# A change to a kernel

A Trainium2 kernel in raw Bass. Each change is traced through the code before it is run; then its result is given, and at the end why.

## The inputs

From the reference program:

~~~python
kernel_name = 'mk_sandwich_d1_jaxref_r8_29bc3e'
~~~

The reference program's inputs, by name, type and shape:

~~~text
L0_attn_hidden_states: float32 [2, 1024, 512]
L0_attn_w_in: float32 [1284, 512]
L0_attn_conv_w: float32 [768, 4]
L0_attn_conv_b: float32 [768]
L0_attn_A_log: float32 [4]
L0_attn_D: float32 [4]
L0_attn_dt_bias: float32 [4]
L0_attn_w_out: float32 [512, 512]
L0_attn_ln1_w: float32 [512]
L0_attn_ln2_w: float32 [512]
L0_attn_gate_w: float32 [1792, 512]
L0_attn_up_w: float32 [1792, 512]
L0_attn_down_w: float32 [512, 1792]
L0_ffn_lora_A: float32 [8, 16, 512]
L0_ffn_lora_B: float32 [8, 512, 16]
L0_ffn_W: float32 [512, 512]
L0_ffn_bias: float32 [512]
L0_ffn_lora_weights: float32 [8]
~~~

## The kernel

This version passes the check below. Parts that the changes do not touch are left out, as marked.

~~~python
from contextlib import ExitStack
import concourse.bass as bass
from concourse import mybir
F32 = mybir.dt.float32
F32R = mybir.dt.float32r
ALU = mybir.AluOpType
ACT = mybir.ActivationFunctionType
P = 128
EPS = 1e-5
BATCH, SEQ, D_MODEL = 2, 1024, 512
HEADS, STATE, TAPS = 4, 128, 4
D_INNER = 512
# ... lines 13 to 16 left out
KD = D_MODEL // P
TILES = 4
BT = TILES * P
# ... lines 20 to 24 left out
CONV = 2 + HEADS
IN_GROUPS = [("dt", 2 * D_INNER + 2 * P, 0)] + \
# ... lines 27 to 29 left out
NG = len(IN_GROUPS)
IN_AT = [[9, 10], [0, 1, 2], [3, 4, 5], [6, 7, 8]]
# ... lines 32 to 35 left out
        self.sem = ctx.enter_context(nc.semaphore(name))
        self.per = per
        self.base = SEED if seeded else 0
    def at(self, block, n=None):
        return (block + self.base) * self.per + (self.per if n is None else n)
# ... lines 41 to 50 left out
def state_space_phase(nc, x, w_in, w_out, conv_w, conv_b, a_log, d_skip, dt_bias, ln1, h_scratch):
    with ExitStack() as ctx:
        def sb(name, shape, dt=F32):
            return ctx.enter_context(nc.sbuf_tensor(name, shape, dt))
# ... lines 55 to 60 left out
        wdt = sb("wdt", [P, KD, 2 * HEADS], F32R)
        wo_hi, wo_lo = sb("wo_hi", [P, HEADS, D_MODEL], F32R), sb("wo_lo", [P, HEADS, D_MODEL], F32R)
        xin = sb("xin", [P, TILES, D_MODEL])
        zt_hi, zt_lo = sb("zt_hi", [P, KD, BT], F32R), sb("zt_lo", [P, KD, BT], F32R)
# ... lines 65 to 86 left out
        y32 = sb("y32", [P, HEADS, P])
        y_hi, y_lo = sb("y_hi", [P, HEADS, P], F32R), sb("y_lo", [P, HEADS, P], F32R)
        ident, upper = sb("ident", [P, P]), sb("upper", [P, P])
        after_f, ones_f = xb32[:, 0, :], xb32[:, 1, :]
        after, ones = sb("after", [P, P], F32R), sb("ones", [P, P], F32R)
        ln1_sb, cw_sb, cb_sb = sb("ln1_sb", [P, KD]), sb("cw_sb", [P, CONV, TAPS]), sb("cb_sb", [P, CONV])
        head_sb = sb("head_sb", [P, 3, HEADS])
        neg_a = sb("neg_a", [P, HEADS])
        mhalf = sb("mhalf", [P, TILES])
        bn = sb("bn", [P, TILES, 6])
        mv = sb("mv", [P, TILES, 2])
        lt = sb("lt", [P, 8, TILES])
# ... lines 99 to 105 stand in the diff
        p_in = [psum("p_in0"), psum("p_in1")]
        p_tr, p_d, p_s, p_y, p_st, p_o = (psum(n) for n in ("p_tr", "p_d", "p_s", "p_y", "p_st", "p_o"))
        ln1_in, par_in, wout_in = (sig(n, 1, False) for n in ("ln1_in", "par_in", "wout_in"))
        win_in = [sig(f"win_in{k}", 1, False) for k in range(KD)]
        x_in = sig("x_in", 32, False)
        xr_in = [sig(f"xr_in{u}", 16, False) for u in range(TILES)]
# ... lines 112 to 117 left out
        dve = {n: sig(n, per) for n, per in dict(
            bn_made=TILES, mean_var=TILES, normed=TILES, zt_lo_made=TILES, tap=4 * CONV, hist=1,
            dt_abs=1, dt_step=14, dt_tail=4, dt_ready=1, xb_copied=4, xb_lo_made=4, wd_made=4, xs_made=4,
            t1=4, t2=4, att_made=4, s_lo_made=4, s_updated=4, y_gated=4, y_lo_made=4, xhat=4, h_made=4).items()}
        act = {n: sig(n, per) for n, per in dict(
            zt_hi_made=TILES, in_out=NG, silu_made=CONV, dt_exp=1, dec_made=4, ecs_made=4, c_hi_made=4, b_hi_made=4,
            xb_hi_made=4, att_hi_made=4, cp_hi_made=4, xs_hi_made=4, s_hi_made=4, y_hi_made=4).items()}
        pool = {n: sig(n, per) for n, per in dict(
# ... lines 126 to 135 stand in the diff
            return cxs(i, 2 * BT, HEADS * BT).rearrange("p (h t) -> p h t", h=HEADS)[:, :, u * P:(u + 1) * P]
        def z_of(i, u):
            v = zs[:, bass.ds((i % 2) * ZS, ZS)]
            return v.rearrange("p (h t) -> p h t", h=HEADS)[:, :, u * P:(u + 1) * P]
        def per_head(v):
            return v.rearrange("p (h o) -> p h o", o=1).broadcast_to([P, HEADS, P])
# ... lines 142 to 147 left out
        def _(sp):
            def load_x(i):
                for b in range(BATCH):
                    src = x_blocks[b, bass.ds(i, 1)].rearrange("o p c d -> (o p) c d")
                    sp.dma_start(xin[:, b * CPB:(b + 1) * CPB, :], src).then_inc(x_in.sem, 16)
# ... lines 153 to 176 left out
            def body(i, first, more):
                if more:
                    sp.wait_ge(s["zt_ps"].sem, s["zt_ps"].at(i))
                    load_x(i + 1)
                if not first:
                    for q in range(1, TILES):
                        store_and_load(i - 1, q)
                if more:
# ... lines 185 to 193 left out
            sp.wait_ge(h_out.sem, h_out.at(BLOCKS - 1))
        @block.tensor
        def _(t):
            for v in pe.values():
                v.seed(t)
            def turn(j):
# ... lines 200 to 210 stand in the diff
                    kind, col, _ = IN_GROUPS[g]
# ... lines 212 to 227 stand in the diff
                            for l, r in split_passes(wi_hi, wi_lo, zt_hi, zt_lo):
                                ins = nc.tensor.matmul(bank[:, :], l[:, k, col:col + P], r[:, k, :],
# ... lines 230 to 235 stand in the diff
                nc.tensor.matmul(p_d[:, :], after[:, :], flat(r_hi[:, :, :]), start=True, stop=False)
                nc.tensor.matmul(p_d[:, :], after[:, :], flat(r_lo[:, :, :]), start=False, stop=True).then_inc(s["d_ps"].sem, 1)
                t.wait_ge(s["xb_copied"].sem, s["xb_copied"].at(i, q + 1))
                t.wait_ge(s["xs_made"].sem, s["xs_made"].at(i, q))
                for n in range(2):
                    ins = nc.tensor.transpose(p_tr[:, n * P:(n + 1) * P], xb32[:, n, :], ident[:, :])
                ins.then_inc(s["tr_ps"].sem, 1)
                t.wait_ge(s["c_hi_made"].sem, s["c_hi_made"].at(i, q + 1))
                t.wait_ge(s["c_lo_made"].sem, s["c_lo_made"].at(i, q + 1))
                t.wait_ge(s["b_hi_made"].sem, s["b_hi_made"].at(i, q + 1))
                t.wait_ge(s["b_lo_made"].sem, s["b_lo_made"].at(i, q + 1))
                t.wait_ge(s["t2"].sem, s["t2"].at(i, q))
                for n, (l, r) in enumerate(split_passes(b_hi, b_lo, c_hi, c_lo)):
                    ins = nc.tensor.matmul(p_s[:, :], l[:, :], flat(r[:, :, :]), start=(n == 0), stop=(n == 2))
                ins.then_inc(s["sc_ps"].sem, 1)
                t.wait_ge(s["dec_made"].sem, s["dec_made"].at(i, q + 1))
                nc.tensor.matmul(p_d[:, :], ones[:, :], flat(r_hi[:, :, :]), start=True, stop=False)
                nc.tensor.matmul(p_d[:, :], ones[:, :], flat(r_lo[:, :, :]), start=False, stop=True).then_inc(s["cs_ps"].sem, 1)
            def back(i, q):
                t.wait_ge(s["xs_hi_made"].sem, s["xs_hi_made"].at(i, q + 1))
                t.wait_ge(s["xs_lo_made"].sem, s["xs_lo_made"].at(i, q + 1))
                t.wait_ge(s["s_updated"].sem, s["s_updated"].at(i, q))
                for n, (l, r) in enumerate(split_passes(xb_hi, xb_lo, xs_hi, xs_lo)):
                    ins = nc.tensor.matmul(p_st[:, :], l[:, q % 2, 1, :], flat(r[:, :, :]), start=(n == 0), stop=(n == 2))
                ins.then_inc(s["st_ps"].sem, 1)
                t.wait_ge(s["att_hi_made"].sem, s["att_hi_made"].at(i, q + 1))
                t.wait_ge(s["att_lo_made"].sem, s["att_lo_made"].at(i, q + 1))
                t.wait_ge(s["y_gated"].sem, s["y_gated"].at(i, q))
                for n, (l, r) in enumerate(split_passes(xb_hi, xb_lo, att_hi, att_lo)):
                    nc.tensor.matmul(p_y[:, :], l[:, q % 2, 0, :], flat(r[:, q % 2, :, :]), start=(n == 0), stop=False,
                                     skip_group_check=True)
                t.wait_ge(s["cp_hi_made"].sem, s["cp_hi_made"].at(i, q + 1))
                t.wait_ge(s["cp_lo_made"].sem, s["cp_lo_made"].at(i, q + 1))
                t.wait_ge(s["s_hi_made"].sem, s["s_hi_made"].at(i, q + 1))
                t.wait_ge(s["s_lo_made"].sem, s["s_lo_made"].at(i, q + 1))
                for h in range(HEADS):
                    for n, (l, r) in enumerate(split_passes(s_hi, s_lo, cp_hi, cp_lo)):
                        ins = nc.tensor.matmul(p_y[:, h * P:(h + 1) * P], l[:, q % 2, h, :], r[:, q % 2, h, :], start=False,
                                               stop=(h == HEADS - 1 and n == 2), skip_group_check=True)
                ins.then_inc(s["y_ps"].sem, 1)
            def output(i, q):
                t.wait_ge(wo_lo_made.sem, wo_lo_made.at(0, 1))
                t.wait_ge(s["y_hi_made"].sem, s["y_hi_made"].at(i, q + 1))
                t.wait_ge(s["y_lo_made"].sem, s["y_lo_made"].at(i, q + 1))
                t.wait_ge(s["h_made"].sem, s["h_made"].at(i, q))
                n = 0
                for h in range(HEADS):
                    for l, r in split_passes(y_hi, y_lo, wo_hi, wo_lo):
                        ins = nc.tensor.matmul(p_o[:, :], l[:, h, :], r[:, h, :], start=(n == 0), stop=(n == 3 * HEADS - 1))
                        n += 1
                ins.then_inc(s["o_ps"].sem, 1)
            def body(i, first, more):
                if not first:
                    front(i - 1, 3)
                    back(i - 1, 2)
                    project(i, IN_AT[3])
                    output(i - 1, 2)
                project(i, IN_AT[0][:1])
                if not first:
# ... lines 295 to 306 stand in the diff
                output(i, 0)
                front(i, 2)
                back(i, 1)
                if more:
                    project(i + 1, IN_AT[2])
                output(i, 1)
            t.wait_ge(consts.sem, consts.at(0, 5))
# ... lines 314 to 320 stand in the diff
            body(BLOCKS - 1, False, False)
            front(BLOCKS - 1, 3)
            back(BLOCKS - 1, 2)
            output(BLOCKS - 1, 2)
            back(BLOCKS - 1, 3)
            output(BLOCKS - 1, 3)
        @block.scalar
        def _(a):
            for v in act.values():
                v.seed(a)
            def turn(j):
                for u in range(TILES):
                    a.wait_ge(s["zt_ps"].sem, s["zt_ps"].at(j, u + 1))
# ... lines 334 to 347 stand in the diff
                    else:
                        ins = nc.scalar.activation(zs[:, bass.ds((j % 2) * ZS + n * BT, BT)], p_in[g % 2][:, :], ACT.Silu)
                    ins.then_inc(s["in_out"].sem, 1)
            def dt_exp(j):
                a.wait_ge(s["dt_abs"].sem, s["dt_abs"].at(j))
                nc.scalar.activation(dtt[:, 2, :], dtt[:, 1, :], ACT.Exp, scale=-1.0).then_inc(s["dt_exp"].sem, 1)
            def silu(j, first, count):
                a.wait_ge(s["tap"].sem, s["tap"].at(j, TAPS * (first + count)))
                part = cxs(j, first * BT, count * BT)
                nc.scalar.activation(part, part, ACT.Silu).then_inc(s["silu_made"].sem, count)
            def prepare_b(i, q):
                a.wait_ge(s["sc_ps"].sem, s["sc_ps"].at(i, q))
                a.wait_ge(s["xb_copied"].sem, s["xb_copied"].at(i, q + 1))
                nc.scalar.copy(b_hi[:, :], xb32[:, 1, :]).then_inc(s["b_hi_made"].sem, 1)
            def prepare_c(i, q):
                if q == 0:
                    a.wait_ge(s["silu_made"].sem, s["silu_made"].at(i))
                nc.scalar.copy(c_hi[:, :, :], c_of(i, ORDER[q])).then_inc(s["c_hi_made"].sem, 1)
# ... lines 366 to 368 left out
            def front(i, q):
                b = ORDER[q] // CPB
                a.wait_ge(s["y_ps"].sem, s["y_ps"].at(i, q - 1))
                a.wait_ge(s["s_updated"].sem, s["s_updated"].at(i, q - 1))
                nc.scalar.copy(flat(s_hi[:, q % 2, :, :]), flat(state[:, b, :, :])).then_inc(s["s_hi_made"].sem, 1)
                a.wait_ge(s["d_ps"].sem, s["d_ps"].at(i, q + 1))
                a.wait_ge(s["t1"].sem, s["t1"].at(i, q))
                nc.scalar.activation(flat(dec[:, :, :]), p_d[:, :], ACT.Exp).then_inc(s["dec_made"].sem, 1)
                a.wait_ge(s["tr_ps"].sem, s["tr_ps"].at(i, q + 1))
                nc.scalar.copy(xb_hi[:, q % 2, :, :].rearrange("p n t -> p (n t)"), p_tr[:, 0:2 * P]).then_inc(s["xb_hi_made"].sem, 1)
                a.wait_ge(s["cs_ps"].sem, s["cs_ps"].at(i, q + 1))
                a.wait_ge(s["s_decayed"].sem, s["s_decayed"].at(i, q))
                nc.scalar.activation(flat(ecs[:, :, :]), p_d[:, :], ACT.Exp).then_inc(s["ecs_made"].sem, 1)
            def halves(i, q):
                a.wait_ge(s["xs_made"].sem, s["xs_made"].at(i, q + 1))
                a.wait_ge(s["st_ps"].sem, s["st_ps"].at(i, q))
                nc.scalar.copy(flat(xs_hi[:, :, :]), flat(xs32[:, :, :])).then_inc(s["xs_hi_made"].sem, 1)
                a.wait_ge(s["cp_made"].sem, s["cp_made"].at(i, q + 1))
                nc.scalar.copy(flat(cp_hi[:, q % 2, :, :]), flat(cp32[:, :, :])).then_inc(s["cp_hi_made"].sem, 1)
                a.wait_ge(s["att_made"].sem, s["att_made"].at(i, q + 1))
                nc.scalar.copy(flat(att_hi[:, q % 2, :, :]), flat(att32[:, :, :])).then_inc(s["att_hi_made"].sem, 1)
            def back(i, q):
                a.wait_ge(s["y_gated"].sem, s["y_gated"].at(i, q + 1))
                a.wait_ge(s["o_ps"].sem, s["o_ps"].at(i, q))
                nc.scalar.copy(flat(y_hi[:, :, :]), flat(y32[:, :, :])).then_inc(s["y_hi_made"].sem, 1)
# ... lines 394 to 399 left out
            def body(i, first, more):
                if not first:
                    front(i - 1, 3)
                    halves(i - 1, 3)
                    evacuate(i, IN_AT[3][:1])
                    back(i - 1, 2)
# ... lines 406 to 424 stand in the diff
                    evacuate(i + 1, IN_AT[1][1:])
                front(i, 2)
                halves(i, 2)
                if more:
                    evacuate(i + 1, IN_AT[2][:1])
                back(i, 1)
                prepare(i, 3)
                if more:
                    evacuate(i + 1, IN_AT[2][1:])
            wv = cx[:, 0:KD * D_PROJ].rearrange("p (k n) -> p k n", k=KD)
            def split_w(k):
                a.wait_ge(win_scaled.sem, win_scaled.at(0, k + 1))
                nc.scalar.copy(wi_hi[:, k, :], wv[:, k, 0:NW])
                nc.scalar.copy(wdt[:, k, 0:HEADS], wv[:, k, NW:D_PROJ]).then_inc(wi_hi_made.sem, 1)
            for k in range(KD):
                split_w(k)
            turn(0)
            a.wait_ge(par_in.sem, par_in.at(0, 5 * 16))
            nc.scalar.activation(neg_a[:, :], head_sb[:, 0, :], ACT.Exp).then_inc(neg_a_made.sem, 1)
            evacuate(0, IN_AT[1][:1])
            dt_exp(0)
            evacuate(0, IN_AT[1][1:])
            evacuate(0, IN_AT[2])
            a.wait_ge(wout_in.sem, wout_in.at(0, 16))
            nc.scalar.copy(flat(wo_hi[:, :, :]), zs[:, ZS:ZS + HEADS * D_MODEL]).then_inc(wo_hi_made.sem, 1)
            evacuate(0, IN_AT[3])
# ... lines 451 to 456 left out
            front(last, 3)
            halves(last, 3)
            back(last, 2)
            back(last, 3)
        @block.gpsimd
        def _(g):
            for v in pool.values():
                v.seed(g)
            nc.gpsimd.memset(ident[:, :], 0.0).then_inc(mask_made.sem, 1)
# ... lines 466 to 470 left out
            nc.gpsimd.affine_select(out=ident[:, :], in_=ident[:, :], compare_op=ALU.not_equal, fill=1.0, base=0,
# ... lines 472 to 479 left out
            def norm_scales(j):
# ... lines 481 to 484 left out
                ve, rstd, t1, t2, t3, r1, m1, m2 = (lt[:, n, :] for n in range(8))
# ... lines 486 to 493 left out
                do(nc.gpsimd.tensor_scalar(ve, var, EPS, 1.0, ALU.add, ALU.mult))
# ... lines 495 to 500 left out
                do(nc.gpsimd.tensor_tensor(t2, t1, rstd, ALU.mult))
                do(nc.gpsimd.tensor_scalar(m2, m1, -1.0, 1.0, ALU.mult, ALU.mult))
                after_all()
                do(nc.gpsimd.tensor_scalar(t3, t2, EPS, 1.0, ALU.add, ALU.mult))
# ... lines 505 to 511 left out
            def prepare(i, q):
# ... lines 513 to 516 left out
                g.wait_ge(s["cs_ps"].sem, s["cs_ps"].at(i, q))
# ... lines 518 to 530 left out
            def front(i, q):
                u = ORDER[q]
                g.wait_ge(s["ecs_made"].sem, s["ecs_made"].at(i, q + 1))
                g.wait_ge(s["cp_hi_made"].sem, s["cp_hi_made"].at(i, q))
                waits_apart(g, passed_pool)
                nc.gpsimd.tensor_tensor(cp32[:, :, :], c_of(i, u), ecs[:, :, :], ALU.mult).then_inc(s["cp_made"].sem, 1)
                g.wait_ge(s["xs_hi_made"].sem, s["xs_hi_made"].at(i, q + 1))
                nc.gpsimd.tensor_tensor(flat(xs_lo[:, :, :]), flat(xs32[:, :, :]), flat(xs_hi[:, :, :].bitcast(F32)),
                                        ALU.subtract).then_inc(s["xs_lo_made"].sem, 1)
                g.wait_ge(s["cp_hi_made"].sem, s["cp_hi_made"].at(i, q + 1))
                nc.gpsimd.tensor_tensor(flat(cp_lo[:, q % 2, :, :]), flat(cp32[:, :, :]),
                                        flat(cp_hi[:, q % 2, :, :].bitcast(F32)), ALU.subtract).then_inc(s["cp_lo_made"].sem, 1)
                g.wait_ge(s["att_hi_made"].sem, s["att_hi_made"].at(i, q + 1))
                nc.gpsimd.tensor_tensor(flat(att_lo[:, q % 2, :, :]), flat(att32[:, :, :]),
                                        flat(att_hi[:, q % 2, :, :].bitcast(F32)), ALU.subtract).then_inc(s["att_lo_made"].sem, 1)
                g.wait_ge(s["s_lo_made"].sem, s["s_lo_made"].at(i, q + 1))
                decay = ecs[:, :, P - 1:P].broadcast_to([P, HEADS, P])
                nc.gpsimd.tensor_tensor(state[:, u // CPB, :, :], state[:, u // CPB, :, :], decay, ALU.mult)\
                    .then_inc(s["s_decayed"].sem, 1)
            def body(i, first, more):
                if not first:
                    front(i - 1, 3)
                    prepare(i, 0)
                if more:
                    norm_scales(i + 1)
                front(i, 0)
                prepare(i, 1)
                front(i, 1)
                prepare(i, 2)
                front(i, 2)
# ... lines 561 to 576 left out
            front(BLOCKS - 1, 3)
        @block.vector
        def _(v):
            for e in dve.values():
                e.seed(v)
            def stats(j):
                v.wait_ge(x_in.sem, x_in.at(j))
                v.wait_ge(s["ln_scale"].sem, s["ln_scale"].at(j - 1))
                for u in range(TILES):
                    nc.vector.bn_stats(bn[:, u, :], xin[:, u, :]).then_inc(s["bn_made"].sem, 1)
# ... lines 587 to 590 left out
            def normalise(j):
                v.wait_ge(s["ln_scale"].sem, s["ln_scale"].at(j))
                for u in range(TILES):
                    nc.vector.tensor_scalar(xin[:, u, :], xin[:, u, :], lz[:, 0, u:u + 1], lz[:, 1, u:u + 1],
                                            ALU.mult, ALU.add).then_inc(s["normed"].sem, 1)
            def turn(j):
# ... lines 597 to 603 stand in the diff
                    n = IN_GROUPS[g][2]
                    acc = cxs(j, n * BT, BT).rearrange("p (b t) -> p b t", b=BATCH)
                    v.wait_ge(s["in_out"].sem, s["in_out"].at(j, g + 1))
                    if g == 1:
                        v.wait_ge(s["cp_made"].sem, s["cp_made"].at(j - 2))
                    waits_apart(v, passed_vector)
                    nc.vector.tensor_scalar(acc, raw[:, n, :, 0:CW], cw_sb[:, n, 0:1], cb_sb[:, n:n + 1],
                                            ALU.mult, ALU.add).then_inc(s["tap"].sem, 1)
                    for k in range(1, TAPS):
                        v.wait_ge(s["tap"].sem, s["tap"].at(j, (g - 1) * TAPS + k))
                        waits_apart(v, passed_vector)
                        nc.vector.scalar_tensor_tensor(out=acc, in0=raw[:, n, :, k:k + CW], scalar=cw_sb[:, n, k:k + 1],
                                                       in1=acc, op0=ALU.mult, op1=ALU.add).then_inc(s["tap"].sem, 1)
            def keep_history(j):
                v.wait_ge(s["tap"].sem, s["tap"].at(j))
                nc.vector.tensor_copy(raw[:, :, :, 0:TAPS - 1].rearrange("p n b t -> p (n b) t"),
                                      raw[:, :, :, CW:].rearrange("p n b t -> p (n b) t")).then_inc(s["hist"].sem, 1)
            xd, ax, ed, t3, t4, t5, t6, t7 = (dtt[:, n, :] for n in range(8))
            dt_tail = s["dt_tail"]
            def chain(j, n, ins):
# ... lines 624 to 634 stand in the diff
                v.wait_ge(s["dt_exp"].sem, s["dt_exp"].at(j))
                chain(j, 3, nc.vector.tensor_scalar(t3, ed, 2.0, None, ALU.add))
                chain(j, 4, nc.vector.reciprocal(t4, t3))
                chain(j, 5, nc.vector.tensor_tensor(t5, ed, t4, ALU.mult))
                chain(j, 6, nc.vector.tensor_tensor(t6, t5, t5, ALU.mult))
                terms = [1.0 / (2 * k + 1) for k in range(1, 8)]
                nc.vector.tensor_scalar(t7, t6, terms[-1], None, ALU.mult).then_inc(s["dt_step"].sem, 1)
                n = 7
                for c in reversed(terms[:-1]):
                    v.wait_ge(s["dt_step"].sem, s["dt_step"].at(j, n))
                    nc.vector.scalar_tensor_tensor(out=t7, in0=t7, scalar=c, in1=t6, op0=ALU.add, op1=ALU.mult)\
# ... lines 646 to 648 left out
                nc.vector.scalar_tensor_tensor(out=t7, in0=t7, scalar=1.0, in1=t5, op0=ALU.add, op1=ALU.mult)\
# ... lines 650 to 652 left out
            def dt_write(j):
# ... lines 654 to 657 left out
                nc.vector.scalar_tensor_tensor(out=dtv[:, :], in0=t7, scalar=2.0, in1=t3, op0=ALU.mult, op1=ALU.add)\
# ... lines 659 to 668 left out
            def prepare(i, q):
# ... lines 670 to 672 left out
                v.wait_ge(s["tr_ps"].sem, s["tr_ps"].at(i, q))
# ... lines 674 to 681 left out
            def front(i, q):
                u = ORDER[q]
                v.wait_ge(s["xb_hi_made"].sem, s["xb_hi_made"].at(i, q + 1))
                nc.vector.tensor_tensor(xb_lo[:, q % 2, :, :].rearrange("p n t -> p (n t)"), p_tr[:, 0:2 * P],
# ... lines 686 to 689 left out
                v.wait_ge(s["xs_made"].sem, s["xs_made"].at(i, q))
# ... lines 691 to 694 left out
                nc.vector.tensor_tensor(xs32[:, :, :], over_heads(p_tr[:, 0:P]), per_head(wd[:, :]), ALU.mult)\
                    .then_inc(s["xs_made"].sem, 1)
# ... lines 697 to 701 left out
                v.wait_ge(s["sc_ps"].sem, s["sc_ps"].at(i, q + 1))
                nc.vector.tensor_tensor(flat(att32[:, :, :]), p_s[:, :], flat(att32[:, :, :]), ALU.mult)\
                    .then_inc(s["t2"].sem, 1)
                v.wait_ge(s["t2"].sem, s["t2"].at(i, q + 1))
                for h in range(HEADS):
                    ins = nc.vector.scalar_tensor_tensor(out=att32[:, h, :], in0=ident[:, :], scalar=head_sb[:, 1, h:h + 1],
                                                         in1=att32[:, h, :], op0=ALU.mult, op1=ALU.add)
                ins.then_inc(s["att_made"].sem, 1)
            def back(i, q):
                b = ORDER[q] // CPB
                v.wait_ge(s["st_ps"].sem, s["st_ps"].at(i, q + 1))
                v.wait_ge(s["s_decayed"].sem, s["s_decayed"].at(i, q + 1))
                sv = flat(state[:, b, :, :])
                nc.vector.tensor_tensor(sv, p_st[:, :], sv, ALU.add).then_inc(s["s_updated"].sem, 1)
                v.wait_ge(s["y_ps"].sem, s["y_ps"].at(i, q + 1))
                v.wait_ge(s["y_hi_made"].sem, s["y_hi_made"].at(i, q))
                v.wait_ge(s["y_lo_made"].sem, s["y_lo_made"].at(i, q))
                waits_apart(v, passed_vector)
                j, u = (i, ORDER[q]) if q >= 0 else (i - 1, ORDER[q + TILES])
                nc.vector.tensor_tensor(y32[:, :, :], p_y[:, :].rearrange("p (h t) -> p h t", h=HEADS), z_of(j, u), ALU.mult)\
                    .then_inc(s["y_gated"].sem, 1)
            def low_y(i, q):
                v.wait_ge(s["y_hi_made"].sem, s["y_hi_made"].at(i, q + 1))
                nc.vector.tensor_tensor(flat(y_lo[:, :, :]), flat(y32[:, :, :]), flat(y_hi[:, :, :].bitcast(F32)),
                                        ALU.subtract).then_inc(s["y_lo_made"].sem, 1)
            def output(i, q):
                j, n = (i, q) if q >= 0 else (i - 1, q + TILES)
                u = ORDER[n]
                v.wait_ge(xr_in[u].sem, xr_in[u].at(j))
                waits_apart(v, passed_vector)
                keep = lnk[:, bass.ds(j * 2 * TILES, 2 * TILES)]
                nc.vector.tensor_scalar(xr[:, u, :], xr[:, u, :], keep[:, u:u + 1], keep[:, TILES + u:TILES + u + 1],
                                        ALU.mult, ALU.add).then_inc(s["xhat"].sem, 1)
                v.wait_ge(s["xhat"].sem, s["xhat"].at(i, q + 1))
                v.wait_ge(s["o_ps"].sem, s["o_ps"].at(i, q + 1))
                nc.vector.tensor_tensor(xr[:, u, :], p_o[:, :], xr[:, u, :], ALU.add).then_inc(s["h_made"].sem, 1)
            def rest(i, q, before=2):
                if before:
                    back(i, q - 1)
                if before > 1:
                    output(i, q - 2)
                if before:
                    low_y(i, q - 1)
            def body(i, first, more):
                if not first:
                    take_state(i - 1, 3)
                    front(i - 1, 3)
                    rest(i - 1, 3)
                    dt_write(i)
                    convolve(i, CONV_AT[3][:-1])
                    prepare(i, 0)
                    convolve(i, CONV_AT[3][-1:])
                    keep_history(i)
# ... lines 755 to 771 stand in the diff
                    dt_finish(i + 1)
                    convolve(i + 1, CONV_AT[1])
                take_state(i, 2)
                front(i, 2)
                rest(i, 2)
                prepare(i, 3)
                if more:
# ... lines 779 to 787 left out
            def low_w(k):
# ... lines 789 to 791 left out
                nc.vector.tensor_tensor(wdt[:, k, HEADS:], wv[:, k, NW:D_PROJ], wdt[:, k, 0:HEADS].bitcast(F32), ALU.subtract)\
# ... lines 793 to 798 left out
            normalise(0)
# ... lines 800 to 802 left out
            turn(0)
            v.wait_ge(par_in.sem, par_in.at(0, 5 * 16))
            dt_start(0)
# ... lines 806 to 821 left out
            front(last, 3)
            rest(last, 3)
            back(last, 3)
            output(last, 2)
            low_y(last, 3)
            output(last, 3)
def mlp_phase(nc, x, ln2, gate, up, down, lora_a, lora_b, w_ffn, ffn_bias, lora_coef, h_scratch, out):
    with ExitStack() as ctx:
        def sb(name, shape, dt=F32):
            return ctx.enter_context(nc.sbuf_tensor(name, shape, dt))
# ... lines 832 to 835 left out
        D = D_MODEL
        PIECE = 2
# ... lines 838 to 842 left out
        ZT = KD * BT
        zt_hi, zt_lo = sb("zt2_hi", [P, 2 * ZT], F32R), sb("zt2_lo", [P, 2 * ZT], F32R)
# ... lines 845 to 853 left out
        bias = sb("bias", [P, D])
        ident = sb("ident2", [P, P])
# ... lines 856 to 871 left out
        pe = {n: sig(n, per) for n, per in dict(
            g_ps=FT, u_ps=FT, dn_ps=FT, z2_ps=TILES, z3_ps=TILES, f_ps=TILES).items()}
        act = {n: sig(n, per) for n, per in dict(
            silu_made=FT, m_hi_made=FT, gu_hi_made=FT, dn_hi_made=FT, z2_hi_made=TILES, z3_hi_made=TILES).items()}
        dve = {n: sig(n, per) for n, per in dict(
# ... lines 877 to 879 left out
            f_made=TILES, bn_3=TILES, mv_3=TILES, n3_made=TILES).items()}
        pool = {n: sig(n, per) for n, per in dict(
            gu_lo_made=FT, st_h=3 * TILES, sc_h=TILES, st_1=3, sc_1=1, st_2=3, sc_2=1, st_3=3 * TILES, sc_3=TILES,
            x1_made=TILES, out_made=TILES).items()}
# ... lines 884 to 888 left out
        def zts(t, j, first, count):
            return t[:, bass.ds((j % 2) * ZT + first, count)]
# ... lines 891 to 898 left out
        def _(sp):
# ... lines 900 to 915 left out
            def load_piece(c):
                cols = slice(c * PIECE * P, (c + 1) * PIECE * P)
                for n, w in enumerate((gate, up)):
                    sp.dma_start(w_gu[:, :, n, cols], w[:, cols].rearrange("(k p) f -> p k f", p=P)).then_inc(piece_in[c].sem, 16)
                sp.dma_start(w_dn[:, c * PIECE:(c + 1) * PIECE, :],
                             down[cols, :].rearrange("(f p) d -> p f d", p=P)).then_inc(piece_in[c].sem, 16)
# ... lines 922 to 929 left out
            for dst, src in ((z3, lora_a), (fo, lora_b), (coef, lora_coef), (bias, ffn_bias)):
# ... lines 931 to 934 left out
            def body(j, tail, more):
# ... lines 936 to 938 left out
                if more:
                    load_tile(j + 1, 0)
                for u in range(TILES):
                    if more and u + 1 < TILES:
# ... lines 943 to 956 left out
        def _(t):
            for v in pe.values():
                v.seed(t)
            def turn_z2(j, u):
                t.wait_ge(s["z2_made"].sem, s["z2_made"].at(j, u + 1))
                t.wait_ge(s["z2_lo_made"].sem, s["z2_lo_made"].at(j, u))
                for k in range(KD):
                    ins = nc.tensor.transpose(p_x[:, k * P:(k + 1) * P], hz[:, u % 2, k * P:(k + 1) * P], ident[:, :])
                ins.then_inc(s["z2_ps"].sem, 1)
            def turn_z3(j, u, more):
                t.wait_ge(s["z3_made"].sem, s["z3_made"].at(j, u + 1))
                t.wait_ge(s["z3_lo_made"].sem, s["z3_lo_made"].at(j, u))
                if more:
                    t.wait_ge(s["z2_lo_made"].sem, s["z2_lo_made"].at(j + 2, u))
                for k in range(KD):
                    ins = nc.tensor.transpose(p_x[:, k * P:(k + 1) * P], z3[:, k * P:(k + 1) * P], ident[:, :])
# ... lines 973 to 982 left out
            def gate_up(j, f, which):
                n = 0
                bank = (p_g, p_u)[which]
                for k in range(KD):
                    for l, r in split_passes(gu_hi, gu_lo, zt_hi, zt_lo):
                        ins = nc.tensor.matmul(bank[:, :], l[:, f % 2, k, which, :], zts(r, j, k * BT, BT),
# ... lines 989 to 1003 left out
            def body(j, tail, more):
                t.wait_ge(s["z2_lo_made"].sem, s["z2_lo_made"].at(j))
                for f in range(FT):
# ... lines 1007 to 1021 left out
                    if tail and f in Z3_AT:
                        turn_z3(j - 1, Z3_AT[f], more)
                    if tail and f in F_AT:
                        linear(j - 1, F_AT[f])
                    if more and f in F_AT:
# ... lines 1027 to 1041 left out
        def _(a):
            for v in act.values():
                v.seed(a)
            def split_gu(j, n, f):
                cols = slice(f * P, (f + 1) * P)
                a.wait_ge(w_scaled.sem, w_scaled.at(0, (f // PIECE + 1) * KD))
                a.wait_ge(s["u_ps"].sem, s["u_ps"].at(j, n))
                for w in range(2):
                    ins = nc.scalar.copy(gu_hi[:, f % 2, :, w, :], w_gu[:, :, w, cols])
                ins.then_inc(s["gu_hi_made"].sem, 1)
            def split_dn(j, f):
                a.wait_ge(s["dn_ps"].sem, s["dn_ps"].at(j, f - 1))
                nc.scalar.copy(dn_hi[:, f % 2, :], w_dn[:, f, :]).then_inc(s["dn_hi_made"].sem, 1)
            def turn_z2(j, u):
                a.wait_ge(s["z2_ps"].sem, s["z2_ps"].at(j, u + 1))
                a.wait_ge(s["u_ps"].sem, s["u_ps"].at(j - 2))
                nc.scalar.copy(zt_tile(zt_hi, j, u), p_x[:, :].rearrange("p (k t) -> p k t", k=KD))\
                    .then_inc(s["z2_hi_made"].sem, 1)
            def turn_z3(j, u):
                a.wait_ge(s["z3_ps"].sem, s["z3_ps"].at(j, u + 1))
                a.wait_ge(s["f_ps"].sem, s["f_ps"].at(j, u))
                nc.scalar.copy(z3t_hi[:, :, :].rearrange("p k t -> p (k t)"), p_x[:, :]).then_inc(s["z3_hi_made"].sem, 1)
            def body(j, tail, more):
                for f in range(FT):
                    if f < FT - 1:
                        split_gu(j, f, f + 1)
                    elif more:
# ... lines 1069 to 1072 left out
                    if more and f - 1 in F_AT:
# ... lines 1074 to 1079 left out
                    nc.scalar.copy(m_hi[:, f % 2, :], m32[:, :]).then_inc(s["m_hi_made"].sem, 1)
                    if not tail and f == FT - 3:
                        a.wait_ge(lora_added.sem, lora_added.at(0, KD))
                        nc.scalar.copy(we_hi[:, :, :], x1[:, :, :]).then_inc(we_hi_made.sem, 1)
# ... lines 1084 to 1094 left out
        def _(g):
# ... lines 1096 to 1098 left out
            nc.gpsimd.memset(ident[:, :], 0.0).then_inc(ident_zero.sem, 1)
            g.wait_ge(ident_zero.sem, ident_zero.at(0, 1))
            nc.gpsimd.affine_select(out=ident[:, :], in_=ident[:, :], compare_op=ALU.not_equal, fill=1.0, base=0,
                                    pattern=[[-1, P]], channel_multiplier=1).then_inc(consts.sem, 1)
            g.wait_ge(consts.sem, consts.at(0, 2))
            def chain(step, made, j, n0, row, cols, rms):
                mean, var = mv[:, row, cols, 0], mv[:, row, cols, 1]
                t0, t1, t2, t3 = (tmp[:, row, n, cols] for n in range(4))
                def then(n, ins):
                    ins.then_inc(step.sem, 1)
                    g.wait_ge(step.sem, step.at(j, n0 + n))
                    waits_apart(g, passed_pool)
                if rms:
                    then(1, nc.gpsimd.tensor_tensor(t0, mean, mean, ALU.mult))
                    then(2, nc.gpsimd.tensor_tensor(t1, t0, var, ALU.add))
                    then(3, nc.gpsimd.tensor_scalar(t2, t1, EPS, 1.0, ALU.add, ALU.mult))
                    nc.gpsimd.tensor_tensor(scl[:, row, 0, cols], t2, mhalf[:, cols], ALU.pow).then_inc(made.sem, 1)
                else:
                    then(1, nc.gpsimd.tensor_scalar(t2, var, EPS, 1.0, ALU.add, ALU.mult))
                    then(2, nc.gpsimd.tensor_tensor(scl[:, row, 0, cols], t2, mhalf[:, cols], ALU.pow))
                    then(3, nc.gpsimd.tensor_tensor(t0, mean, scl[:, row, 0, cols], ALU.mult))
                    nc.gpsimd.tensor_scalar(scl[:, row, 1, cols], t0, -1.0, 1.0, ALU.mult, ALU.mult).then_inc(made.sem, 1)
            def split_lo(j, n, f):
                cols = slice(f * P, (f + 1) * P)
                g.wait_ge(s["gu_hi_made"].sem, s["gu_hi_made"].at(j, n))
                for w in range(2):
                    ins = nc.gpsimd.tensor_tensor(gu_lo[:, f % 2, :, w, :], w_gu[:, :, w, cols],
                                                  gu_hi[:, f % 2, :, w, :].bitcast(F32), ALU.subtract)
                ins.then_inc(s["gu_lo_made"].sem, 1)
            def norm_h(j, u):
# ... lines 1129 to 1131 left out
                chain(s["st_h"], s["sc_h"], j, 3 * u, H, slice(u, u + 1), True)
            def end(j, u):
                g.wait_ge(s["n3_made"].sem, s["n3_made"].at(j, u + 1))
                nc.gpsimd.tensor_tensor(fo[:, :], fo[:, :], x1[:, u, :], ALU.add).then_inc(s["out_made"].sem, 1)
            def norm_3(j, u):
                g.wait_ge(s["mv_3"].sem, s["mv_3"].at(j, u + 1))
                waits_apart(g, passed_pool)
                chain(s["st_3"], s["sc_3"], j, 3 * u, N3, slice(u, u + 1), False)
# ... lines 1140 to 1144 left out
            def first_sum(j):
                g.wait_ge(x1_in.sem, x1_in.at(j))
                for u in range(TILES):
                    g.wait_ge(s["n1_made"].sem, s["n1_made"].at(j, u + 1))
                    nc.gpsimd.tensor_tensor(x1[:, u, :], x1[:, u, :], hr[:, u, :], ALU.add).then_inc(s["x1_made"].sem, 1)
# ... lines 1150 to 1190 left out
        def _(v):
# ... lines 1192 to 1200 left out
            def scale_weights(c):
                v.wait_ge(piece_in[c].sem, piece_in[c].at(0, 48))
                v.wait_ge(par_in.sem, par_in.at(0, 16))
                cols = slice(c * PIECE * P, (c + 1) * PIECE * P)
# ... lines 1205 to 1219 left out
            def turn_z2(j, u):
                v.wait_ge(s["z2_hi_made"].sem, s["z2_hi_made"].at(j, u + 1))
                nc.vector.tensor_tensor(zt_tile(zt_lo, j, u), p_x[:, :].rearrange("p (k t) -> p k t", k=KD),
                                        zt_tile(zt_hi, j, u).bitcast(F32), ALU.subtract).then_inc(s["z2_lo_made"].sem, 1)
            def sums(j):
# ... lines 1225 to 1227 left out
                for u in range(TILES):
                    nc.vector.tensor_tensor(hr[:, u, :], p_m[u][:, :], hr[:, u, :], ALU.add).then_inc(s["h2_made"].sem, 1)
# ... lines 1230 to 1251 left out
            def linear(j, u):
                v.wait_ge(s["f_ps"].sem, s["f_ps"].at(j, u + 1))
                v.wait_ge(out_done.sem, out_done.at(j, 16 * u))
                nc.vector.tensor_tensor(fo[:, :], p_f[:, :], bias[:, :], ALU.add).then_inc(s["f_made"].sem, 1)
# ... lines 1256 to 1261 left out
            def body(j, tail, more):
                for f in range(FT):
# ... lines 1264 to 1285 left out
                    if not tail:
                        if f % PIECE == 0 and f // PIECE + 1 < PIECES:
                            scale_weights(f // PIECE + 1)
                        if f in LORA_AT:
# ... lines 1290 to 1292 left out
                            nc.vector.tensor_tensor(x1[:, k, :], p_f[:, :], x1[:, k, :], ALU.add).then_inc(lora_added.sem, 1)
# ... lines 1294 to 1368 left out
~~~

## The check

Each version is built for the chip and then run in the instruction-level simulator with its race detector on. The run must end, and the outputs must be finite and agree with the reference within bounds. A version can fail by a data race, a semaphore race, a deadlock, NaN or inf, wrong values, a read of memory that it has not written, or a refusal by the build. The simulator fills memory that was never written with NaN and refuses most reads of bytes that still belong to an earlier tile.

## Change 1, to the kernel above

~~~diff
--- before.py
+++ after.py
@@ -99,7 +99,6 @@
         lz = sb("lz", [P, 2, TILES])
         lnk = sb("lnk", [P, BLOCKS * 2 * TILES])
         DH = TILES * HEADS
-        dtraw = sb("dtraw", [P, TILES, 2 * HEADS])
         dtt = sb("dtt", [P, 8, DH])
         dtv, a_hi, a_lo = sb("dtv", [P, DH]), sb("a_hi", [P, DH], F32R), sb("a_lo", [P, DH])
         wd = sb("wd", [P, HEADS])
@@ -126,10 +125,12 @@
             ln_step=11, ln_scale=1, r_made=4, mdt_made=4, c_lo_made=4, b_lo_made=4, att_lo_made=4, cp_made=4,
             cp_lo_made=4, xs_lo_made=4, s_decayed=4).items()}
         pe = {n: sig(n, per) for n, per in dict(
-            zt_ps=TILES, in_ps=NG, d_ps=4, cs_ps=4, tr_ps=4, sc_ps=4, y_ps=4, st_ps=4, o_ps=4).items()}
+            zt_ps=TILES, in_ps=NG, dt_turned=1, d_ps=4, cs_ps=4, tr_ps=4, sc_ps=4, y_ps=4, st_ps=4, o_ps=4).items()}
         s = {**dve, **act, **pool, **pe}
         passed_pool, passed_vector = (ctx.enter_context(nc.semaphore(n)) for n in ("passed_pool", "passed_vector"))
         block = ctx.enter_context(nc.Block())
+        turn_banks = [p_in[1], p_tr, p_s, p_in[0]]
+        dt_ps = p_in[0][:, 0:TILES * 2 * HEADS].rearrange("p (u e) -> p u e", u=TILES)
         def cxs(i, first, count):
             return cx[:, bass.ds((i % 2) * CX + first, count)]
         def c_of(i, u):
@@ -200,11 +201,16 @@
                 for u in range(TILES):
                     t.wait_ge(s["normed"].sem, s["normed"].at(j, u + 1))
                     if u == 0:
+                        t.wait_ge(s["in_out"].sem, s["in_out"].at(j - 1, NG - 1))
+                    if u == 1:
+                        t.wait_ge(s["xs_made"].sem, s["xs_made"].at(j - 1, 1))
+                    if u == 2:
+                        t.wait_ge(s["t2"].sem, s["t2"].at(j - 1, 1))
+                    if u == 3:
                         t.wait_ge(s["in_out"].sem, s["in_out"].at(j - 1))
-                    if u >= 2:
-                        t.wait_ge(s["zt_lo_made"].sem, s["zt_lo_made"].at(j, u - 1))
                     for k in range(KD):
-                        ins = nc.tensor.transpose(p_in[u % 2][:, k * P:(k + 1) * P], xin[:, u, k * P:(k + 1) * P], ident[:, :])
+                        ins = nc.tensor.transpose(turn_banks[u][:, k * P:(k + 1) * P], xin[:, u, k * P:(k + 1) * P],
+                                                  ident[:, :])
                     ins.then_inc(s["zt_ps"].sem, 1)
             def project(j, groups):
                 for g in groups:
@@ -212,16 +218,16 @@
                     if g == 0:
                         t.wait_ge(s["zt_lo_made"].sem, s["zt_lo_made"].at(j))
                     t.wait_ge(s["in_out"].sem, s["in_out"].at(j, max(g - 1, 0)))
+                    if g == 2:
+                        t.wait_ge(s["dt_abs"].sem, s["dt_abs"].at(j))
                     bank = p_in[g % 2]
                     if kind == "dt":
-                        for u in range(TILES):
-                            n = 0
-                            for w in (zt_hi, zt_lo):
-                                for k in range(KD):
-                                    ins = nc.tensor.matmul(bank[:, u * 2 * HEADS:(u + 1) * 2 * HEADS],
-                                                           w[:, k, u * P:(u + 1) * P], wdt[:, k, :],
-                                                           start=(n == 0), stop=(n == 2 * KD - 1))
-                                    n += 1
+                        n = 0
+                        for z in (zt_hi, zt_lo):
+                            for k in range(KD):
+                                ins = nc.tensor.matmul(bank[0:2 * HEADS, :], wdt[:, k, :], z[:, k, :],
+                                                       start=(n == 0), stop=(n == 2 * KD - 1))
+                                n += 1
                     else:
                         n = 0
                         for k in range(KD):
@@ -230,6 +236,12 @@
                                                        start=(n == 0), stop=(n == 3 * KD - 1))
                                 n += 1
                     ins.then_inc(s["in_ps"].sem, 1)
+            def turn_dt(j):
+                t.wait_ge(s["in_out"].sem, s["in_out"].at(j, 1))
+                for u in range(TILES):
+                    ins = nc.tensor.matmul(dt_ps[:, u, :], y32[0:2 * HEADS, u, :], ident[0:2 * HEADS, 0:2 * HEADS],
+                                           start=True, stop=True)
+                ins.then_inc(s["dt_turned"].sem, 1)
             def front(i, q):
                 t.wait_ge(s["r_made"].sem, s["r_made"].at(i, q + 1))
                 t.wait_ge(s["ecs_made"].sem, s["ecs_made"].at(i, q))
@@ -295,12 +307,15 @@
                     back(i, -1)
                 front(i, 0)
                 project(i, IN_AT[0][1:])
+                if more:
+                    turn(i + 1)
                 if not first:
                     output(i, -1)
                 if more:
-                    turn(i + 1)
                     project(i + 1, IN_AT[1][:1])
                 front(i, 1)
+                if more:
+                    turn_dt(i + 1)
                 back(i, 0)
                 if more:
                     project(i + 1, IN_AT[1][1:])
@@ -314,7 +329,9 @@
             turn(0)
             t.wait_ge(wi_lo_made.sem, wi_lo_made.at(0, KD))
             t.wait_ge(wi_lo_pool.sem, wi_lo_pool.at(0, 2))
-            project(0, IN_AT[1] + IN_AT[2] + IN_AT[3])
+            project(0, IN_AT[1][:2])
+            turn_dt(0)
+            project(0, IN_AT[1][2:] + IN_AT[2] + IN_AT[3])
             body(0, True, True)
             with nc.tensor.Fori(1, BLOCKS - 1) as i:
                 body(i, False, True)
@@ -334,14 +351,14 @@
                     if u == 0:
                         a.wait_ge(s["in_ps"].sem, s["in_ps"].at(j - 1))
                     nc.scalar.copy(zt_hi[:, :, u * P:(u + 1) * P],
-                                   p_in[u % 2][:, :].rearrange("p (k t) -> p k t", k=KD)).then_inc(s["zt_hi_made"].sem, 1)
+                                   turn_banks[u][:, :].rearrange("p (k t) -> p k t", k=KD)).then_inc(s["zt_hi_made"].sem, 1)
             def evacuate(j, groups):
                 for g in groups:
                     kind, _, n = IN_GROUPS[g]
                     a.wait_ge(s["in_ps"].sem, s["in_ps"].at(j, g + 1))
                     if kind == "dt":
-                        a.wait_ge(s["dt_abs"].sem, s["dt_abs"].at(j - 1))
-                        ins = nc.scalar.copy(dtraw[:, :, :].rearrange("p u e -> p (u e)"), p_in[g % 2][:, 0:TILES * 2 * HEADS])
+                        a.wait_ge(s["y_lo_made"].sem, s["y_lo_made"].at(j - 1, 0))
+                        ins = nc.scalar.copy(y32[0:2 * HEADS, :, :].rearrange("p u t -> p (u t)"), p_in[g % 2][0:2 * HEADS, :])
                     elif kind == "conv":
                         a.wait_ge(s["hist"].sem, s["hist"].at(j - 1))
                         ins = nc.scalar.copy(raw[:, n, :, TAPS - 1:], p_in[g % 2][:, :].rearrange("p (b t) -> p b t", b=BATCH))
@@ -406,19 +423,20 @@
                     evacuate(i, IN_AT[3][1:])
                     activate(i)
                 evacuate(i, IN_AT[0][:1])
+                front(i, 0)
                 if not first:
                     back(i, -1)
-                front(i, 0)
                 halves(i, 0)
+                evacuate(i, IN_AT[0][1:])
+                if more:
+                    turn(i + 1)
                 prepare(i, 1)
-                evacuate(i, IN_AT[0][1:])
-                if more:
-                    turn(i + 1)
+                if more:
                     evacuate(i + 1, IN_AT[1][:1])
                 front(i, 1)
+                halves(i, 1)
                 if more:
                     dt_exp(i + 1)
-                halves(i, 1)
                 back(i, 0)
                 prepare(i, 2)
                 if more:
@@ -597,7 +615,7 @@
                 for u in range(TILES):
                     v.wait_ge(s["zt_hi_made"].sem, s["zt_hi_made"].at(j, u + 1))
                     cols = slice(u * P, (u + 1) * P)
-                    nc.vector.tensor_tensor(zt_lo[:, :, cols], p_in[u % 2][:, :].rearrange("p (k t) -> p k t", k=KD),
+                    nc.vector.tensor_tensor(zt_lo[:, :, cols], turn_banks[u][:, :].rearrange("p (k t) -> p k t", k=KD),
                                             zt_hi[:, :, cols].bitcast(F32), ALU.subtract).then_inc(s["zt_lo_made"].sem, 1)
             def convolve(j, groups):
                 for g in groups:
@@ -624,11 +642,11 @@
                 ins.then_inc(s["dt_step"].sem, 1)
                 v.wait_ge(s["dt_step"].sem, s["dt_step"].at(j, n))
             def dt_start(j):
-                v.wait_ge(s["in_out"].sem, s["in_out"].at(j, 1))
+                v.wait_ge(s["dt_turned"].sem, s["dt_turned"].at(j))
                 x3 = xd.rearrange("p (u h) -> p u h", u=TILES)
                 bias = head_sb[:, 2:3, :].broadcast_to([P, TILES, HEADS])
-                chain(j, 1, nc.vector.tensor_tensor(x3, dtraw[:, :, 0:HEADS], dtraw[:, :, HEADS:], ALU.add))
-                chain(j, 2, nc.vector.tensor_tensor(x3, x3, bias, ALU.add))
+                chain(j, 1, nc.vector.tensor_tensor(x3, dt_ps[:, :, 0:HEADS], bias, ALU.add))
+                chain(j, 2, nc.vector.tensor_tensor(x3, dt_ps[:, :, HEADS:], x3, ALU.add))
                 nc.vector.scalar_tensor_tensor(out=ax, in0=xd, scalar=-1.0, in1=xd, op0=ALU.mult, op1=ALU.max)\
                     .then_inc(s["dt_abs"].sem, 1)
             def dt_finish(j):
@@ -755,17 +773,21 @@
                 if more:
                     stats(i + 1)
                 if not first:
-                    rest(i, 0)
+                    back(i, -1)
                 take_state(i, 0)
                 front(i, 0)
+                if more:
+                    normalise(i + 1)
+                if not first:
+                    low_y(i, -1)
+                    output(i, -2)
                 prepare(i, 1)
                 if more:
-                    normalise(i + 1)
-                if more:
                     turn(i + 1)
-                    dt_start(i + 1)
                 take_state(i, 1)
                 front(i, 1)
+                if more:
+                    dt_start(i + 1)
                 rest(i, 1, 1 if first else 2)
                 prepare(i, 2)
                 if more:
~~~

### Trace

1. Hunks in order.
- `dtraw` is removed.
- `dt_turned=1` joins `pe`; `turn_banks = [p_in[1], p_tr, p_s, p_in[0]]`; `dt_ps` views columns 0..31 of `p_in[0]`.
- PE `turn` uses the four banks, with waits on `in_out`, `xs_made`, `t2`.
- `project`: g=2 waits on `dt_abs`; the dt product becomes [8, 512] with `wdt` stationary.
- New `turn_dt` reads `y32[0:8]` and `ident` and writes `dt_ps`.
- PE body: `turn` precedes `output(i, -1)`; `turn_dt` follows `front(i, 1)`. The prologue splits group list [0,1,2].
- ACT `turn` reads the new banks; dt evacuation goes to `y32[0:8]`, waiting on `y_lo_made`; body reordered.
- DVE `turn` and `dt_start` read the new places; body reordered.

2. Shapes. `wdt[:, k, :]` is [128, 8] and `z[:, k, :]` is [128, 512], so the result is [8, 512], one 2 KiB bank. There are 8 matmuls, n = 0..7, with start at 0 and stop at 7. ACT copies [8, 512] into `y32[0:8]`, viewed as [8, 4, 128]. `turn_dt` takes [8, 128] stationary and [8, 8] identity, both float32, giving [128, 8] at columns 8u..8u+7. Token u*128+t lands on partition t, entry u; e = 0..3 is the high-weight part and 4..7 the low part, as `dt_start` sums them. Each u has `start=True`: the Trainium skill says such a matmul clears the bank's written bits, not its data. Nothing accumulates across the four, so the earlier three results stay intact.

3. `dt_start` operands. The first add has PSUM `dt_ps` and SBUF bias, the second PSUM `dt_ps` and SBUF `x3`: one PSUM input each. `chain` waits on its step between them, so `x3` is read after landing. Legal.

4. Is `turn_banks[0]`, `p_in[1]`, free? Its last tenant in block j-1 is group 9. `in_out.at(j - 1, NG - 1)` counts 10 evacuations, groups 0..9. `p_in[0]` was last used by group 10, and u=3 waits for all 11. For j=0 the targets lie at or below the seed, so the first trip passes.

5. Is `p_tr` free at u=1? In block i its readers at q=0 are ACT `xb_hi`, then DVE `xb_lo` (after `xb_hi_made`), then `xs32`, which increments `xs_made` to `at(i, 1)`. PE waits for that value. `p_s` is read by the multiply that increments `t2`; u=2 waits for `t2.at(i, 1)`. The next writers of both banks are in PE `front(i, 1)`, issued after `project(i + 1, [0])`, whose g=0 waits for all four `zt_lo_made`. DVE's `zt_lo` follows ACT's `zt_hi_made`, so both readers are finished before the refill, and they never read one bank together.

6. `p_in[0]` next: group 0 writes after `zt_lo_made.at(j)`; ACT evacuates; `turn_dt` waits for `in_out.at(j, 1)`; DVE reads after `dt_turned`. Group 2 would overwrite it, but waits for `dt_abs.at(j)`, incremented after both reading steps have been waited for. Group 1 sits in `p_in[1]`. In the prologue PE runs groups 0, 1, `turn_dt(0)`, then 2; ACT evacuates 0 first and DVE starts at `dt_turned`. No cycle there.

7. Can `y32` be overwritten while in use? ACT's dt copy for block i+1 waits for `y_lo_made.at(i, 0)`, reached by `low_y(i, -1)`, the last reader of the value `back(i, -1)` wrote. That `low_y` itself waits for `y_hi_made.at(i, 0)`, so the ACT reader is covered too. The next writer is DVE `back(i, 0)` in `rest(i, 1)`. DVE has already waited for `dt_turned` in `dt_start(i + 1)`, which implies PE's reads and ACT's write are complete. In the first block the wait equals the seed and `back(0, 0)` comes later by the same path. In the last block there is no dt tenant. `back` rewrites all 128 partitions, so no dt row leaks into `y_hi`.

8. `low_y(i, -1)` now precedes `output(i, -2)`, whose `o_ps.at(i, -1)` wait used to stand in front. Does `y_lo` get overwritten while PE `output(i - 1, 2)` reads it? ACT `back(i, -1)` waits for `o_ps.at(i, -1)` before incrementing `y_hi_made` to `at(i, 0)`, and `low_y` waits for that. The order is retained transitively.

9. Deadlock, middle block, first half. PE: group 9, `back(i,-1)`, `front(i,0)`, group 10, `turn(i+1)`, `output(i,-1)`, group 0. ACT: evacuate 9, `front(i,0)`, `back(i,-1)`, `halves(i,0)`, evacuate 10, `turn`, `prepare(i,1)`, evacuate 0. DVE: `back(i,-1)`, `take_state`, `front(i,0)`, `normalise`, `low_y(i,-1)`, `output(i,-2)`, `prepare(i,1)`, `turn`. ACT `front(i,0)` needs `y_ps.at(i,-1)` and `s_updated.at(i,-1)`, both from earlier steps, and PE `front(i,0)`, which does not need `y_hi`. DVE `back(i,-1)` needs PE `back(i,-1)`, whose `y_gated.at(i,-1)` and `s_updated.at(i,-1)` come from DVE `back(i-1,2)`. `normalise` needs pool `norm_scales(i+1)`, fed by `stats` ahead of all this. PE `turn` needs normalise, `xs_made`, `t2` and ACT evacuation 10, none downstream. PE `output(i,-1)` needs ACT `back(i,-1)`, DVE `low_y(i,-1)` and `output(i,-2)`; the last waits only for PE `output(i-1,2)`. ACT `turn` does not wait for DVE `turn`. It runs through.

10. Second half. PE: `front(i,1)`, `turn_dt`, `back(i,0)`, groups 1 and 2. ACT: `front(i,1)`, `halves(i,1)`, `dt_exp`, `back(i,0)`. DVE: `front(i,1)`, `dt_start`, `rest(i,1)`. `halves(i,1)` waits for `st_ps.at(i,1)`, from PE `back(i,0)`, behind `turn_dt`, which needs evacuation 0, already ahead on ACT. DVE `dt_start` needs only `turn_dt`. `dt_exp` then finds `dt_abs`; `low_y(i,0)` needs ACT `back(i,0)`, which follows it. `output(i,-1)` needs PE `output(i,-1)`, done. Group 2 needs `dt_abs`, ahead of `rest`. No circular wait.

11. Moved writers. `zt_hi` is rewritten only after `in_ps.at(j - 1)`, all projections of the block; `zt_lo` follows `zt_hi_made`. `xin` is normalised after `ln_scale` and reloaded after `zt_ps`. Removing `dtraw` also removes the `dt_abs` wait at evacuation; its buffer is gone and nothing printed still names it. `dt_turned` has one incrementer, on the last of the four matmuls; the Trainium skill says matmuls complete in program order, so it covers all four.

12. Left-out lines hold the bodies of some prepares and the `psum` helper; every bank comes from one helper, and `p_s`, `p_o` are used at full 512 width, so `p_tr` fits. The riskiest new access is the loan of `y32` to dt rows, closed before by `y_lo_made.at(j - 1, 0)` and after by DVE's `dt_turned` wait. No fault has been found; a pass is forecast, with the builder's treatment of the 8-row operands as the residual doubt.

Verdict before the run: it passes the check (chance of passing: 83 in 100).

### Result

The version passed the check.

## Why change 1 passed

A near version failed with a data race:

~~~text
PsumBankConflict: PSUM bank conflict (core 0): PE WRITE(p_tr) and the earlier Activation READ(p_tr) both use PSUM bank 2, partitions 0-31, and nothing orders them: the earlier instruction is Activation instruction #48 and engine PE is only synchronized with Activation instructions through #47.
Prior Instruction I-1675 : ACT TensorCopy wait:S[tr_ps]>=10 out=[dt.float32r@xb_hi_set+256:[[512, 128], [1, 256]]] in=[dt.float32@p_tr_set:[[512, 128], [1, 256]]]  update:S[xb_hi_made]++1
[cut]
~~~

From that version to this one:

~~~diff
--- before.py
+++ after.py
@@ -131,5 +131,5 @@
         block = ctx.enter_context(nc.Block())
         turn_banks = [p_in[1], p_tr, p_s, p_in[0]]
-        dt_ps = p_tr[:, 2 * P:2 * P + TILES * 2 * HEADS].rearrange("p (u e) -> p u e", u=TILES)
+        dt_ps = p_in[0][:, 0:TILES * 2 * HEADS].rearrange("p (u e) -> p u e", u=TILES)
         def cxs(i, first, count):
             return cx[:, bass.ds((i % 2) * CX + first, count)]
@@ -219,4 +219,6 @@
                         t.wait_ge(s["zt_lo_made"].sem, s["zt_lo_made"].at(j))
                     t.wait_ge(s["in_out"].sem, s["in_out"].at(j, max(g - 1, 0)))
+                    if g == 2:
+                        t.wait_ge(s["dt_abs"].sem, s["dt_abs"].at(j))
                     bank = p_in[g % 2]
                     if kind == "dt":
@@ -237,5 +239,4 @@
             def turn_dt(j):
                 t.wait_ge(s["in_out"].sem, s["in_out"].at(j, 1))
-                t.wait_ge(s["dt_abs"].sem, s["dt_abs"].at(j - 1))
                 for u in range(TILES):
                     ins = nc.tensor.matmul(dt_ps[:, u, :], y32[0:2 * HEADS, u, :], ident[0:2 * HEADS, 0:2 * HEADS],
~~~

The place most easily broken is the bank that holds the turned dt. `turn_dt(i + 1)` follows `front(i, 1)`, whose last wait is on `dec_made`. ACT issues the `xb_hi` copy out of `p_tr` right after the `dec` activation, so PE knows nothing of that copy.

The near version kept `dt_ps` in `p_tr`, at columns from `2 * P`. Its message names a PE write of `p_tr` against ACT's read into `xb_hi_set+256`, the odd half, so odd `q`. PE was synchronized through #47, likely `dec`; the copy is #48. Disjoint columns do not help: by message and Trainium skill the conflict goes by bank and partitions.

This version puts `dt_ps` in `p_in[0]`. Every earlier reader there is finished: group 0 waited for `zt_lo_made.at(j)`, which follows `zt_hi_made`, and `turn_dt` waits for `in_out` at `(j, 1)`, the evacuation of group 0. The next writer, group 2, is held by the new `if g == 2:` wait on `dt_abs`, raised after both adds that read `dt_ps` were waited for. Group 1 uses `p_in[1]`.

The loan of `y32` is bounded by `y_lo_made.at(j - 1, 0)` before and DVE's `dt_turned` wait ahead of `back(i, 0)` after. The simulator pass does not settle the chip, which was not run.

The trace in hindsight. The forecast was right. Step 6 decided it: it walked `p_in[0]` from group 0 through `turn_dt` to group 2 and found both guards. Step 5 closed the other loaned banks.

Step 9 has one false statement: DVE `output(i, -2)` "waits only for PE `output(i-1,2)`". That function first waits for `xr_in[u]`, a load on the sync queue, and for its own `xhat`; the printed lines do not show the whole sync path.

Step 12 ranks the `y32` loan riskiest; the near run failed at the place of `dt_ps`.

Steps 4 and 7 rest on seed values, and step 12 on the `psum` helper, in left-out lines. The result settles that the build accepts the 8-row operands and that the new queue orders end in the simulator.

To carry over. When a small result is parked in a PSUM bank shared with other data, check that the writer has waited for every reader of that bank, not just of its columns, and that the bank's next writer waits for the parked result's last reader.
